# A change to a kernel

A Trainium2 kernel in raw Bass. Each change is traced through the code before it is run; then its result is given, and at the end why.

## The inputs

From the reference program:

~~~python
kernel_name = 'mk_seq_preln_d1_jaxref_r8_6dc7f8'
~~~

The reference program's inputs, by name, type and shape:

~~~text
L0_attn_x: float32 [32, 256, 128]
L0_attn_conv_w: float32 [3, 128]
L0_attn_W_bc: float32 [128, 32]
L0_attn_b_bc: float32 [32]
L0_attn_W_dt: float32 [128, 8]
L0_attn_b_dt: float32 [8]
L0_attn_W_dtp: float32 [8, 128]
L0_attn_b_dtp: float32 [128]
L0_attn_A_log: float32 [128, 16]
L0_attn_Dcoeff: float32 [128]
L0_ffn_ln1_g: float32 [128]
L0_ffn_ln1_b: float32 [128]
L0_ffn_w1: float32 [512, 128]
L0_ffn_b1: float32 [512]
L0_ffn_ln2_g: float32 [512]
L0_ffn_ln2_b: float32 [512]
L0_ffn_w2: float32 [128, 512]
L0_ffn_b2: float32 [128]
~~~

## The kernel

This version passes the check below. Parts that the changes do not touch are left out, as marked.

~~~python
from contextlib import ExitStack
import concourse.bass as bass
import concourse.mybir as mybir
F32 = mybir.dt.float32
BF16 = mybir.dt.bfloat16
ALU = mybir.AluOpType
ACT = mybir.ActivationFunctionType
AX = mybir.AxisListType
P = 128
SEQ = 256
NSTATE = 16
DSUB = P // NSTATE
CHUNK = 512
NB = CHUNK // SEQ
TT = CHUNK // P
QUAD = 4
BLOCKS = P // DSUB
PAIRS = BLOCKS // 2
ROUNDS_I = BLOCKS // QUAD
# ... lines 20 to 28 stand in the diff
for _name, _n in (("conv", 3), ("bB", 1), ("bC", 1), ("bdtp", 1), ("D", 1), ("g1", 1), ("lb1", 1),
                  ("b1", HC), ("g2", HC), ("lb2", HC), ("Alog", BLOCKS),
                  ("wB", P), ("wC", P), ("w1T", HID), ("w2T", HID)):
# ... lines 32 to 42 stand in the diff
        self.base, self.i = base, i
    def __add__(self, n):
        return Item(self.base + n, self.i)
    def times(self, per, plus):
        v = per * self.base + plus
        return v if self.i is None else self.i * (2 * per) + v
# ... lines 49 to 51 left out
def wait(eng, sem, value):
    if isinstance(value, int) and value <= 0:
        return
    eng.wait_ge(sem, value)
def preln_ssm_ffn(nc, x, cols, dt_rows, b2_row, out, n_chunks):
    ctx = ExitStack()
    def sb(name, shape, dt=F32):
        return ctx.enter_context(nc.sbuf_tensor(name, shape, dt))
    def pb(name):
        return ctx.enter_context(nc.psum_tensor(name, [P, CHUNK], F32))
    def sem(name):
        return ctx.enter_context(nc.semaphore(name))
    with ctx:
        consts = sb("consts", [P, NCOLS])
        dtw = sb("dtw", [8, 2 * P + 1])
        b2r = sb("b2r", [1, P])
        ident = sb("ident", [P, P])
# ... lines 69 to 75 stand in the diff
        diag_conv = sb("diag_conv", [P, 3, P])
        diag_D = sb("diag_D", [P, P])
        neg_a = sb("neg_a", [P, BLOCKS])
        w_pre = sb("w_pre", [P, P])
        b_pre = sb("b_pre", [P, 1])
# ... lines 81 to 84 left out
        w1g = sb("w1g", [P, HID])
# ... lines 86 to 89 left out
        const_row = sb("const_row", [P, P])
        def col(name):
            a, n = COLS[name]
            return consts[:, a:a + n]
        xf = sb("xf", [P, 2, TT, P])
        xb = sb("xb", [P, 2, TT, P])
# ... lines 96 to 99 left out
        zT = sb("zT", [P, 2, NB, SEQ + 2])
        u = sb("u", [P, CHUNK])
        B_rep = sb("B_rep", [P, 2, CHUNK])
        C_rep = sb("C_rep", [P, 2, CHUNK])
        relu_pre = sb("relu_pre", [P, CHUNK])
        abs_pre = sb("abs_pre", [P, CHUNK])
        exp_pre = sb("exp_pre", [P, CHUNK])
        ln_pre = sb("ln_pre", [P, CHUNK])
        drive_in = sb("drive_in", [P, 2, CHUNK])
# ... lines 109 to 115 stand in the diff
        stats_b = sb("stats_b", [P, TT, 6])
        mom_b = sb("mom_b", [P, 7, TT])
        rstd_b = sb("rstd_b", [P, TT])
        zz = sb("zz", [P, TT, P])
        zzT = sb("zzT", [P, CHUNK])
        x2c = sb("x2c", [P, TT, P])
        hid = sb("hid", [P, HC, CHUNK])
# ... lines 123 to 135 stand in the diff
        s_pe = sem("pe_setup")
        s_act = sem("act_setup")
        s_xf = [sem("xf_loaded0"), sem("xf_loaded1")]
# ... lines 139 to 142 left out
        s_ztps, s_zt, s_conv, s_u = sem("zT_psum"), sem("zT_ready"), sem("conv_psum"), sem("u_ready")
        s_preps, s_bps, s_cps = sem("pre_psum"), sem("B_psum"), sem("C_psum")
        s_abs, s_exp, s_ln = sem("abs_ready"), sem("exp_ready"), sem("ln_ready")
        s_b, s_c = sem("B_ready"), sem("C_ready")
        s_dt, s_dtx = sem("dt_ready"), sem("dtx_ready")
        s_hi, s_mid, s_rest, s_lo = sem("hi_ready"), sem("mid_ready"), sem("rest_ready"), sem("lo_ready")
        s_dps, s_ips = sem("dt_spread"), sem("dtx_spread")
        s_decay, s_driven, s_state = sem("decay_ready"), sem("driven_ready"), sem("state_ready")
        s_gated, s_sum, s_skip = sem("gated_ready"), sem("quad_summed"), sem("skip_term")
        s_y, s_ytps, s_x2 = sem("y_ready"), sem("yT_psum"), sem("x2_ready")
        s_bstat, s_brstd, s_zz = sem("back_stats"), sem("back_rstd"), sem("zz_ready")
        s_zztps, s_zzt = sem("zzT_psum"), sem("zzT_ready")
        s_h1, s_gelu, s_sq = sem("hidden_psum"), sem("gelu_ready"), sem("square_ready")
        s_x2c, s_h2, s_h2c = sem("x2_const_ready"), sem("ffnT_psum"), sem("ffnT_ready")
        s_sums, s_sumsc, s_means, s_otps = sem("sums_psum"), sem("sums_ready"), sem("means_psum"), sem("ffn_psum")
        s_tstat, s_trstd, s_res = sem("tail_stats"), sem("tail_rstd"), sem("result_ready")
# ... lines 159 to 161 left out
        def chunk(view, item):
            if item.i is None:
                return view[item.base]
# ... lines 165 to 181 stand in the diff
        def _(sp):
            for q in (0, 1):
                sp.sem_inc(s_out[q], 16)
            def load_front(h):
                q = h.base % 2
                wait(sp, s_z, h.times(1, -1))
                sp.dma_start(xf[:, q], chunk(x_v, h)).then_inc(s_xf[q], 16)
            sp.dma_start(consts[:, :], cols).then_inc(s_consts, 16)
            sp.dma_start(dtw[:, :], dt_rows).then_inc(s_consts, 16)
# ... lines 191 to 198 stand in the diff
                    wait(sp, s_zz, h.times(1, -1))
                    sp.dma_start(xb[:, q], chunk(x_v, h)).then_inc(s_xb[q], 16)
                if live(s, COEF):
                    h = s + 1
                    qh = h.base % 2
                    wait(sp, s_ips, h.times(BLOCKS, -BLOCKS))
                    for part, ready in enumerate((s_hi, s_mid, s_lo)):
                        wait(sp, ready, h.times(1, 1))
                        for j in range(QUAD):
                            sp.dma_start(stacked[32 * part:32 * part + 32, qh, j],
                                         parts[32 * j:32 * j + 32, part]).then_inc(s_stack[qh], 16)
# ... lines 210 to 217 left out
        def _(pool):
# ... lines 219 to 238 left out
            for n in range(NSTATE):
                for i in range(ROUNDS_I):
                    a = 32 * i + DSUB * i
                    w = flat[:, a:a + DSUB]
                    last = g.affine_select(out=w, in_=w, compare_op=ALU.not_equal, fill=1.0,
                                           base=-DSUB * n, pattern=[[-1, DSUB]], channel_multiplier=1)
                last.then_inc(s_pool, 1)
# ... lines 246 to 252 stand in the diff
                    g.tensor_tensor(rstd_f[:, :], mom_f[:, 6], minus_half[:, :], ALU.pow).then_inc(s_frstd, 1)
                def rstd_back():
                    wait(pool, s_bstat, h_b.times(5, 5))
                    wait(pool, s_zz, h_b.times(1, 0))
                    g.tensor_tensor(rstd_b[:, :], mom_b[:, 6], minus_half[:, :], ALU.pow).then_inc(s_brstd, 1)
# ... lines 258 to 268 stand in the diff
                    if live(s, SCAN):
                        wait(pool, s_state, s.times(BLOCKS, 2 * pair + 2))
                        if pair % 2 == 0:
                            wait(pool, s_sum, s.times(ROUNDS_I, pair // 2 + 1 - 4))
                        if pair == 0:
                            wait(pool, s_c, s.times(1, 1))
                        g.tensor_tensor(
                            gated[:, pair // 2, 2 * (pair % 2):2 * (pair % 2) + 2, :],
# ... lines 277 to 302 stand in the diff
            a.activation(neg_a[:, :], col("Alog"), ACT.Exp).then_inc(s_act, 1)
            act.wait_ge(s_act, 1)
            a.activation(neg_a[:, :], neg_a[:, :], ACT.Copy, scale=-1.0).then_inc(s_act, 1)
            act.wait_ge(s_act, 2)
            def step(s):
                q = s.base % 2
                h_f, h_c, h_b, h_t = s + FRONT, s + COEF, s + BACK, s + TAIL
# ... lines 310 to 322 stand in the diff
                def pre_ln():
                    wait(act, s_exp, h_c.times(1, 1))
                    a.activation(ln_pre[:, :], exp_pre[:, :], ACT.Ln, bias=1.0).then_inc(s_ln, 1)
# ... lines 326 to 336 stand in the diff
                        wait(act, s_stack[1 - qc], (h_c + -1).halves(16 * 12, 16 * 12))
                    a.copy(parts[:, 0], drive_in[:, :, :]).then_inc(s_hi, 1)
                def mid_part():
                    wait(act, s_rest, h_c.times(1, 1))
                    a.copy(parts[:, 1], rest[:, :, :]).then_inc(s_mid, 1)
                def copy_y():
                    wait(act, s_sum, h_b.times(ROUNDS_I, ROUNDS_I))
                    wait(act, s_ytps, h_b.times(1, 0))
                    a.copy(y_sb[:, :], y_ps[:, :]).then_inc(s_y, 1)
                def copy_zT():
                    wait(act, s_ztps, h_f.times(1, 1))
                    wait(act, s_skip, h_f.times(1, -1))
                    wait(act, s_dtx, h_f.times(1, -1))
# ... lines 350 to 367 stand in the diff
                    a.activation(hid_sq[:, 2 * n:2 * n + 2], hid[:, 2 * n:2 * n + 2],
                                 ACT.Square).then_inc(s_sq, 1)
                def copy_ffnT():
                    wait(act, s_h2, h_t.times(1, 1))
                    wait(act, s_otps, h_t.times(1, 0))
                    a.copy(ffnT[:, :], side[1][:, :]).then_inc(s_h2c, 1)
# ... lines 374 to 416 stand in the diff
            steps(act, rest_of_setup, step)
        @block.vector
        def _(dve):
            v = nc.vector
            done = [0]
            def link(ins):
# ... lines 423 to 430 stand in the diff
            for n in range(3):
                link(v.tensor_scalar(diag_conv[:, n], ident[:, :], col("conv")[:, n:n + 1], None, ALU.mult))
            link(v.tensor_scalar(diag_D[:, :], ident[:, :], col("D"), None, ALU.mult))
# ... lines 434 to 443 stand in the diff
                link(v.scalar_tensor_tensor(wtmp[:, :, :], w_raw, -1.0, w_raw, ALU.mult, ALU.max))
                link(v.reduce_sum(wsum[:, :], wtmp[:, :, :], AX.X))
                dve.wait_ge(s_pe, 2)
# ... lines 447 to 453 stand in the diff
                link(v.tensor_scalar(wq[:, :, :], wtmp[:, :, :], -1.0, RINT, ALU.max, ALU.add))
                link(v.tensor_scalar(wtmp[:, :, :], wq[:, :, :], RINT, None, ALU.subtract))
                for m in range(2):
                    last = v.scalar_tensor_tensor(wq[:, m], wtmp[:, m], wscale[:, m:m + 1], w_raw[:, m],
# ... lines 458 to 461 left out
                for c in range(HC):
                    v.tensor_scalar(w2g[:, c], wq[:, 1, c * P:(c + 1) * P], col("g2")[:, c:c + 1], None, ALU.mult)
                    last = v.tensor_scalar(lb2m[:, c], ones[:, :], col("lb2")[:, c:c + 1], None, ALU.mult)
# ... lines 465 to 468 left out
                for c in range(HC):
                    last = v.tensor_tensor(w2c[:, c], w2g[:, c], y_ps[:, P:2 * P], ALU.subtract)
                link(last)
# ... lines 472 to 492 stand in the diff
                    v.tensor_tensor(m[:, 1], stats[:, :, 1], stats[:, :, 4], ALU.subtract)
                    v.tensor_tensor(m[:, 2], stats[:, :, 2], stats[:, :, 5], ALU.add).then_inc(done, 1)
                    wait(dve, done, h.times(per, 2))
                    v.tensor_scalar(m[:, 4], m[:, 0], 0.5, None, ALU.mult)
                    v.scalar_tensor_tensor(m[:, 3], m[:, 1], 0.25, m[:, 1], ALU.mult, ALU.mult).then_inc(done, 1)
                    wait(dve, done, h.times(per, 3))
                    v.scalar_tensor_tensor(m[:, 5], m[:, 2], 1.0 / P, m[:, 3], ALU.mult, ALU.add).then_inc(done, 1)
                    wait(dve, done, h.times(per, 4))
                    v.tensor_scalar(m[:, 6], m[:, 5], scale, plus, ALU.mult, ALU.add).then_inc(done, 1)
                def norm_stats():
                    wait(dve, s_xf[qn], h_n.halves(16, 16))
                    for n in range(TT):
                        last = v.bn_stats(stats_f[:, n], xf[:, qn, n])
                    last.then_inc(s_fstat, 1)
                    moments(stats_f, mom_f, s_fstat, h_n, 1.0, EPS)
                def norm_z():
                    wait(dve, s_frstd, h_n.times(1, 1))
                    wait(dve, s_ztps, h_n.times(1, 0))
                    for n in range(TT):
                        last = v.tensor_scalar(z[:, n], xf[:, qn, n], mom_f[:, 4, n:n + 1], rstd_f[:, n:n + 1],
                                               ALU.subtract, ALU.mult)
# ... lines 514 to 531 stand in the diff
                        last = v.bn_stats(stats_b[:, n], xb[:, qb, n])
                    last.then_inc(s_bstat, 1)
                    moments(stats_b, mom_b, s_bstat, h_b, 1.0 + EPS, EPS * EPS)
                def back_zz():
                    wait(dve, s_brstd, h_b.times(1, 1))
                    wait(dve, s_zztps, h_b.times(1, 0))
                    for n in range(TT):
                        last = v.tensor_scalar(zz[:, n], xb[:, qb, n], mom_b[:, 4, n:n + 1], rstd_b[:, n:n + 1],
# ... lines 540 to 561 stand in the diff
                    drive_block(s, 0)
                for k in range(BLOCKS):
                    if live(s, SCAN):
                        if k < BLOCKS - 1:
                            drive_block(s, k + 1)
# ... lines 567 to 586 stand in the diff
            mm = nc.tensor.matmul
            pe.wait_ge(s_consts, 48)
            mm(y_ps[:, 0:P], dtw[:, 0:P], dtw[:, P:2 * P], start=True, stop=True)
            mm(y_ps[:, P:P + 1], dtw[:, P:2 * P], dtw[:, 2 * P:2 * P + 1], start=True, stop=True).then_inc(s_pe, 1)
            pe.wait_ge(s_pool, 2 + PARTS + NSTATE)
            pe.wait_ge(s_dve, SETUP_FIRST)
            def rest_of_setup():
                pe.wait_ge(s_dve, SETUP_FIRST + 2)
                mm(y_ps[:, 0:2], ones[:, :], wsum[:, :], start=True, stop=True).then_inc(s_pe, 1)
                pe.wait_ge(s_dve, SETUP_DVE - 3)
# ... lines 597 to 602 left out
                mm(y_ps[:, 2 * P:3 * P], ones[0:1, :], b2r[:, :], start=False, stop=True).then_inc(s_pe, 1)
                pe.wait_ge(s_dve, SETUP_DVE)
            def step(s):
                q = s.base % 2
                h_f, h_c, h_b, h_t = s + FRONT, s + COEF, s + BACK, s + TAIL
                qf = h_f.base % 2
                def spread_block(k):
# ... lines 610 to 621 stand in the diff
                    for j in range(QUAD):
                        last = mm(y_ps[32 * j:32 * j + 32, :], gather[:, i], gated[:, i, j],
                                  start=False, stop=(i == ROUNDS_I - 1), skip_group_check=True)
                    last.then_inc(s_sum, 1)
                def skip_term():
# ... lines 627 to 757 stand in the diff
    import concourse.bacc as bacc
    from concourse.bass_utils import run_bass_kernel_spmd
# ... lines 760 to 790 left out
~~~

## The check

Each version is built for the chip and then run in the instruction-level simulator with its race detector on. The run must end, and the outputs must be finite and agree with the reference within bounds. A version can fail by a data race, a semaphore race, a deadlock, NaN or inf, wrong values, a read of memory that it has not written, or a refusal by the build. The simulator fills memory that was never written with NaN and refuses most reads of bytes that still belong to an earlier tile. The race detector takes semaphore waits and drains, with what follows from them, as order. Queue order serves between TensorE's matmuls and transposes, except in the row-tile case below; on another engine it does not order a compute instruction's write after an earlier compute instruction's read, whatever the distance. It also counts as data races, when nothing orders them, two engines on one PSUM bank and 32-partition quadrant, reads included; two matmuls from different row tiles of one tiling mode into one bank and quadrant; and two Pool instructions in which different Q7 cores both read or both write the same 16 partitions, the cores being counted from each operand's start partition. A wait on an engine's compute instruction covers its earlier compute instructions. Most reads of SBUF or PSUM bytes last written under another tensor's name are refused, padding included.

## Change 1, to the kernel above

~~~diff
--- before.py
+++ after.py
@@ -20,9 +20,10 @@
 HID = 512
 HC = HID // P
 PARTS = 3
-DECAY_BANKS = 3
+DRIVE_BANKS = 3
+DECAYS = 4
 EPS = 1e-5
-SETUP_FIRST, SETUP_DVE = 9, 24
+SETUP_FIRST, SETUP_DVE = 7, 22
 RINT = 1.5 * 2.0 ** 23
 COLS = {}
 _at = 0
@@ -32,11 +33,11 @@
     COLS[_name] = (_at, _n)
     _at += _n
 NCOLS = _at
-def decay_bank(k):
-    return k % DECAY_BANKS if k < BLOCKS - 1 else 1
-def decay_before(k):
+def drive_bank(k):
+    return k % DRIVE_BANKS if k < BLOCKS - 1 else 1
+def drive_before(k):
     for back in range(1, BLOCKS + 1):
-        if decay_bank((k - back) % BLOCKS) == decay_bank(k):
+        if drive_bank((k - back) % BLOCKS) == drive_bank(k):
             return back
 class Item:
     def __init__(self, base, i=None):
@@ -69,7 +70,6 @@
         ones = sb("ones", [P, P])
         avg = sb("avg", [P, P])
         pick_sum = sb("pick_sum", [P, 2, 32])
-        pick_row = sb("pick_row", [P, 2])
         minus_half = sb("minus_half", [P, TT])
         spread = sb("spread", [P, ROUNDS_I, P], BF16)
         gather = sb("gather", [P, ROUNDS_I, 32])
@@ -109,7 +109,7 @@
         rest = sb("rest", [P, 2, CHUNK])
         parts = sb("parts", [P, PARTS, 2, CHUNK], BF16)
         stacked = sb("stacked", [P, 2, QUAD, 2, CHUNK], BF16)
-        driven = sb("driven", [P, 4, CHUNK])
+        decay = sb("decay", [P, DECAYS, CHUNK])
         state = sb("state", [P, 4, 2, CHUNK])
         gated = sb("gated", [P, 4, QUAD, CHUNK])
         y_sb = sb("y_sb", [P, CHUNK])
@@ -123,13 +123,13 @@
         hid_sq = sb("hid_sq", [P, HC, CHUNK])
         ffnT = sb("ffnT", [P, CHUNK])
         sums = sb("sums", [P, CHUNK])
-        mom_t = sb("mom_t", [P, 4, TT])
+        mom_t = sb("mom_t", [P, 5, TT])
         rstd_t = sb("rstd_t", [P, TT])
         ob = sb("ob", [P, 2, TT, P])
-        decay = [pb(f"decay{n}") for n in range(DECAY_BANKS)]
-        inflow = [pb(f"inflow{n}") for n in range(2)]
+        dt_ps = pb("dt_ps")
+        driven = [pb(f"driven{n}") for n in range(DRIVE_BANKS)]
         y_ps = pb("y_ps")
-        side = [pb("side0"), pb("side1")]
+        side = [pb("side0"), pb("side1"), pb("side2")]
         s_consts = sem("consts_loaded")
         s_pool = sem("pool_setup")
         s_dve = sem("dve_setup")
@@ -165,17 +165,17 @@
             return view[bass.ds(item.times(1, 0), 1)].rearrange("c p n d -> p (c n) d")
         def live(s, stage):
             return s.i is not None or 0 <= s.base + stage <= LAST
-        NORM, FRONT, COEF, SCAN, BACK, TAIL = 3, 2, 1, 0, -1, -2
+        FRONT, COEF, SCAN, BACK, TAIL = 2, 1, 0, -1, -2
         def steps(eng, setup_rest, step):
-            for s in (-3, -2, -1):
+            for s in (-2, -1):
                 step(Item(s))
             setup_rest()
             for s in (0, 1):
                 step(Item(s))
-            with eng.Fori(0, (n_chunks - 6) // 2) as i:
+            with eng.Fori(0, (n_chunks - 4) // 2) as i:
                 for par in (0, 1):
                     step(Item(2 + par, i))
-            for s in range(n_chunks - 4, n_chunks + 2):
+            for s in range(n_chunks - 2, n_chunks + 2):
                 step(Item(s))
         block = ctx.enter_context(nc.Block())
         @block.sync
@@ -191,8 +191,8 @@
             sp.dma_start(b2r[:, :], b2_row).then_inc(s_consts, 16)
             def step(s):
                 q = s.base % 2
-                if live(s, NORM):
-                    load_front(s + NORM)
+                if live(s, FRONT):
+                    load_front(s + FRONT)
                 if live(s, SCAN):
                     h = s
                     wait(sp, s_x2c, h.times(1, -1))
@@ -246,7 +246,7 @@
                 pool.wait_ge(s_pool, 3 + PARTS + n)
             def step(s):
                 q = s.base % 2
-                h_n, h_c, h_b, h_t = s + NORM, s + COEF, s + BACK, s + TAIL
+                h_n, h_c, h_b, h_t = s + FRONT, s + COEF, s + BACK, s + TAIL
                 def rstd_norm():
                     wait(pool, s_fstat, h_n.times(5, 5))
                     wait(pool, s_z, h_n.times(1, 0))
@@ -258,11 +258,9 @@
                 def rstd_tail():
                     wait(pool, s_tstat, h_t.times(4, 4))
                     wait(pool, s_res, h_t.times(1, 0))
-                    g.tensor_tensor(rstd_t[:, :], mom_t[:, 3], minus_half[:, :], ALU.pow).then_inc(s_trstd, 1)
-                def residue():
-                    wait(pool, s_hi, h_c.times(1, 1))
-                    g.tensor_tensor(rest[:, :, :], drive_in[:, :, :], parts[:, 0], ALU.subtract).then_inc(s_rest, 1)
+                    g.tensor_tensor(rstd_t[:, :], mom_t[:, 4], minus_half[:, :], ALU.pow).then_inc(s_trstd, 1)
                 def low_part():
+                    wait(pool, s_rest, h_c.times(1, 1))
                     wait(pool, s_mid, h_c.times(1, 1))
                     g.tensor_tensor(parts[:, 2], rest[:, :, :], parts[:, 1], ALU.subtract).then_inc(s_lo, 1)
                 for pair in range(PAIRS):
@@ -277,26 +275,25 @@
                             state[:, pair % 4, :, :],
                             C_rep[:, q, :].unsqueeze(1).broadcast_to([P, 2, CHUNK]),
                             ALU.mult).then_inc(s_gated, 1)
-                    if pair == 3 and live(s, COEF):
-                        residue()
+                    if pair == 0 and live(s, TAIL):
+                        wait(pool, s_res, h_t.times(1, 0))
+                        wait(pool, s_x2, h_t.times(1, 1))
+                        g.tensor_tensor(x2c[:, :, :], xb[:, q],
+                                        const_row[:, :].unsqueeze(1).broadcast_to([P, TT, P]),
+                                        ALU.add).then_inc(s_x2c, 1)
+                    if pair == 1 and live(s, FRONT):
+                        rstd_norm()
                     if pair == 3 and live(s, BACK):
                         rstd_back()
                     if pair == 4 and live(s, COEF):
                         low_part()
-                    if pair == 5 and live(s, TAIL):
+                    if pair == 6 and live(s, TAIL):
                         rstd_tail()
-                    if pair == 6 and live(s, NORM):
-                        rstd_norm()
-                    if pair == 7 and live(s, BACK):
-                        wait(pool, s_res, h_b.times(1, 0))
-                        wait(pool, s_x2, h_b.times(1, 1))
-                        g.tensor_tensor(x2c[:, :, :], xb[:, h_b.base % 2],
-                                        const_row[:, :].unsqueeze(1).broadcast_to([P, TT, P]),
-                                        ALU.add).then_inc(s_x2c, 1)
             steps(pool, lambda: pool.wait_ge(s_dve, SETUP_DVE), step)
         @block.scalar
         def _(act):
             a = nc.scalar
+            HIDDEN_BANK = (1, 2, 0, 1)
             EXP_LN = "natural_log_exp_and_others"
             act.preload_act_table_set(EXP_LN)
             act.wait_ge(s_consts, 48)
@@ -310,13 +307,15 @@
                 qf, qc = h_f.base % 2, h_c.base % 2
                 def exp_block(k):
                     wait(act, s_dps, s.times(BLOCKS, k + 1))
-                    v = decay[decay_bank(k)][:, :].rearrange("p (b t) -> p b t", b=NB)[:, :, 1:]
-                    a.activation(v, v, ACT.Exp, scale=neg_a[:, k:k + 1]).then_inc(s_decay, 1)
+                    wait(act, s_state, s.times(BLOCKS, k + 1 - DECAYS))
+                    starts = lambda v: v.rearrange("p (b t) -> p b t", b=NB)[:, :, 1:]
+                    a.activation(starts(decay[:, k % DECAYS]), starts(dt_ps[:, :]), ACT.Exp,
+                                 scale=neg_a[:, k:k + 1]).then_inc(s_decay, 1)
                 def pre_parts():
                     wait(act, s_preps, h_c.times(1, 1))
                     wait(act, s_dt, h_c.times(1, 0))
-                    a.activation(relu_pre[:, :], side[0][:, :], ACT.Relu, bias=b_pre[:, 0:1])
-                    a.activation(abs_pre[:, :], side[0][:, :], ACT.Abs, bias=b_pre[:, 0:1]).then_inc(s_abs, 1)
+                    a.activation(relu_pre[:, :], side[2][:, :], ACT.Relu, bias=b_pre[:, 0:1])
+                    a.activation(abs_pre[:, :], side[2][:, :], ACT.Abs, bias=b_pre[:, 0:1]).then_inc(s_abs, 1)
                 def pre_exp():
                     wait(act, s_abs, h_c.times(1, 1))
                     a.activation(exp_pre[:, :], abs_pre[:, :], ACT.Exp, scale=-1.0).then_inc(s_exp, 1)
@@ -326,11 +325,11 @@
                 def copy_B():
                     wait(act, s_bps, h_c.times(1, 1))
                     wait(act, s_driven, h_c.times(BLOCKS, -BLOCKS))
-                    a.activation(B_rep[:, qc], side[1][:, :], ACT.Identity, bias=col("bB")).then_inc(s_b, 1)
+                    a.activation(B_rep[:, qc], side[0][:, :], ACT.Identity, bias=col("bB")).then_inc(s_b, 1)
                 def copy_C():
                     wait(act, s_cps, h_c.times(1, 1))
                     wait(act, s_gated, h_c.times(PAIRS, -PAIRS))
-                    a.activation(C_rep[:, qc], side[0][:, :], ACT.Identity, bias=col("bC")).then_inc(s_c, 1)
+                    a.activation(C_rep[:, qc], side[1][:, :], ACT.Identity, bias=col("bC")).then_inc(s_c, 1)
                 def hi_part():
                     wait(act, s_dtx, h_c.times(1, 1))
                     if h_c.i is not None or h_c.base > 0:
@@ -350,18 +349,18 @@
                     a.copy(zT[:, qf, :, 1:SEQ + 1],
                            side[0][:, :].rearrange("p (b t) -> p b t", b=NB)).then_inc(s_zt, 1)
                 def copy_zzT():
-                    wait(act, s_zztps, h_b.times(1, 1))
-                    wait(act, s_h1, h_b.times(HC, 0))
+                    wait(act, s_zztps, h_t.times(1, 1))
+                    wait(act, s_h1, h_t.times(HC, 0))
                     a.copy(zzT[:, :], side[1][:, :]).then_inc(s_zzt, 1)
                 def silu():
-                    wait(act, s_conv, h_f.times(1, 1))
-                    wait(act, s_cps, h_f.times(1, 0))
+                    wait(act, s_conv, h_c.times(1, 1))
+                    wait(act, s_cps, h_c.times(1, 0))
                     a.activation(u[:, :], side[0][:, :], ACT.Silu).then_inc(s_u, 1)
                 def gelu(c):
-                    wait(act, s_h1, h_b.times(HC, c + 1))
+                    wait(act, s_h1, h_t.times(HC, c + 1))
                     if c == 0:
-                        wait(act, s_sums, h_b.times(1, 0))
-                    a.activation(hid[:, c], side[(c + 1) % 2][:, :], ACT.Gelu,
+                        wait(act, s_sums, h_t.times(1, 0))
+                    a.activation(hid[:, c], side[HIDDEN_BANK[c]][:, :], ACT.Gelu,
                                  bias=bias1[:, c:c + 1]).then_inc(s_gelu, 1)
                 def square(n):
                     wait(act, s_gelu, h_t.times(HC, 2 * n + 2))
@@ -374,43 +373,43 @@
                 def copy_sums():
                     wait(act, s_sums, h_t.times(1, 1))
                     wait(act, s_means, h_t.times(1, 0))
-                    a.copy(sums[:, :], side[1][:, :]).then_inc(s_sumsc, 1)
+                    a.copy(sums[:, :], side[0][:, :]).then_inc(s_sumsc, 1)
                 for k in range(BLOCKS):
                     if live(s, SCAN):
                         exp_block(k)
-                    if live(s, TAIL) and k in (1, 2):
-                        square(k - 1)
+                    if k == 0 and live(s, TAIL):
+                        copy_zzT()
+                    if k == 2:
+                        if live(s, COEF):
+                            silu()
+                        if live(s, TAIL):
+                            for c in range(HC):
+                                gelu(c)
+                        act.preload_act_table_set(EXP_LN)
+                    if live(s, TAIL):
+                        if k in (4, 5):
+                            square(k - 4)
+                        if k == 8:
+                            copy_ffnT()
+                        if k == 10:
+                            copy_sums()
+                    if k == 5 and live(s, BACK):
+                        copy_y()
                     if live(s, COEF):
-                        if k == 3:
+                        if k == 6:
                             pre_parts()
-                        if k == 4:
+                        if k == 7:
                             pre_exp()
                             copy_B()
-                        if k == 5:
+                        if k == 8:
                             pre_ln()
+                        if k == 9:
+                            hi_part()
+                        if k == 11:
                             copy_C()
-                        if k == 7:
-                            hi_part()
-                        if k == 10:
                             mid_part()
-                    if k == 5 and live(s, BACK):
-                        copy_y()
-                    if k == 7 and live(s, TAIL):
-                        copy_ffnT()
-                    if k == 9 and live(s, TAIL):
-                        copy_sums()
-                    if k == 12 and live(s, FRONT):
+                    if k == 14 and live(s, FRONT):
                         copy_zT()
-                    if k == 15:
-                        if live(s, BACK):
-                            copy_zzT()
-                        if live(s, FRONT):
-                            silu()
-                        if live(s, BACK):
-                            for c in range(HC):
-                                gelu(c)
-                        if live(s, FRONT) or live(s, BACK):
-                            act.preload_act_table_set(EXP_LN)
             def rest_of_setup():
                 act.wait_ge(s_dve, SETUP_DVE)
             act.wait_ge(s_dve, SETUP_FIRST)
@@ -423,8 +422,7 @@
                 done[0] += 1
                 ins.then_inc(s_dve, 1)
                 dve.wait_ge(s_dve, done[0])
-            for n in range(DECAY_BANKS):
-                v.memset(decay[n][:, :], 0.0)
+            v.memset(decay[:, :, :], 0.0)
             link(v.memset(zT[:, :, :, :], 0.0))
             dve.wait_ge(s_consts, 48)
             dve.wait_ge(s_pool, 2)
@@ -434,10 +432,6 @@
             dve.wait_ge(s_pe, 1)
             link(v.tensor_copy(w_pre[:, :], y_ps[:, 0:P]))
             link(v.tensor_tensor(b_pre[:, :], y_ps[:, P:P + 1], col("bdtp"), ALU.add))
-            link(v.reduce_sum(pick_row[:, 1:2],
-                              ident[:, :].rearrange("p (c r) -> p c r", r=32)[:, :, 16:32], AX.XY))
-            link(v.tensor_scalar(pick_row[:, 0:1], pick_row[:, 1:2], -1.0 / (16 * HID), 1.0 / (16 * HID),
-                                 ALU.mult, ALU.add))
             assert done[0] == SETUP_FIRST
             def rest_of_setup():
                 w_raw = consts[:, COLS["w1T"][0]:COLS["w1T"][0] + 2 * HID].rearrange("p (a n) -> p a n", a=2)
@@ -447,7 +441,6 @@
                 link(v.tensor_scalar(wscale[:, 0:2], y_ps[:, 0:2], 1.0 / (HID * P), 1e-5, ALU.mult, ALU.max))
                 link(v.reciprocal(wscale[:, 2:4], wscale[:, 0:2]))
                 link(v.reciprocal(wscale[:, 0:2], wscale[:, 2:4]))
-                v.tensor_scalar(pick_row[:, 1:2], pick_row[:, 1:2], 1.0 / (16 * HID), None, ALU.mult)
                 for m in range(2):
                     last = v.tensor_scalar(wtmp[:, m], w_raw[:, m], wscale[:, 2 + m:3 + m], 1.0, ALU.mult, ALU.min)
                 link(last)
@@ -472,21 +465,21 @@
                 assert done[0] == SETUP_DVE, done
             def step(s):
                 q = s.base % 2
-                h_n, h_c, h_b, h_t = s + NORM, s + COEF, s + BACK, s + TAIL
+                h_n, h_c, h_b, h_t = s + FRONT, s + COEF, s + BACK, s + TAIL
                 qn, qc, qb, qt = (h.base % 2 for h in (h_n, h_c, h_b, h_t))
                 def drive_block(m, k):
                     wait(dve, s_ips, m.times(BLOCKS, k + 1))
                     if k == 0:
                         wait(dve, s_b, m.times(1, 1))
-                    v.tensor_tensor(driven[:, k % 4], inflow[k % 2][:, :], B_rep[:, m.base % 2],
+                    v.tensor_tensor(driven[drive_bank(k)][:, :], driven[drive_bank(k)][:, :], B_rep[:, m.base % 2],
                                     ALU.mult).then_inc(s_driven, 1)
                 def scan_block(k):
                     wait(dve, s_decay, s.times(BLOCKS, k + 1))
                     wait(dve, s_driven, s.times(BLOCKS, k + 1))
                     if k % 2 == 0:
                         wait(dve, s_gated, s.times(PAIRS, k // 2 + 1 - 4))
-                    v.tensor_tensor_scan(state[:, (k // 2) % 4, k % 2], decay[decay_bank(k)][:, :],
-                                         driven[:, k % 4], 0.0, ALU.mult, ALU.add).then_inc(s_state, 1)
+                    v.tensor_tensor_scan(state[:, (k // 2) % 4, k % 2], decay[:, k % DECAYS],
+                                         driven[drive_bank(k)][:, :], 0.0, ALU.mult, ALU.add).then_inc(s_state, 1)
                 def moments(stats, m, done, h, scale, plus, per=5):
                     wait(dve, done, h.times(per, 1))
                     v.tensor_tensor(m[:, 0], stats[:, :, 1], stats[:, :, 4], ALU.add)
@@ -514,18 +507,21 @@
                     last.then_inc(s_z, 1)
                 def dt_parts():
                     wait(dve, s_ln, h_c.times(1, 1))
-                    wait(dve, s_rest, h_c.times(1, 0))
                     wait(dve, s_zt, h_c.times(1, 1))
                     v.tensor_tensor(drive_in[:, 0], relu_pre[:, :], ln_pre[:, :], ALU.add).then_inc(s_dt, 1)
                     wait(dve, s_dt, h_c.times(1, 1))
                     v.tensor_tensor(drive_in[:, 1].rearrange("p (b t) -> p b t", b=NB),
                                     drive_in[:, 0].rearrange("p (b t) -> p b t", b=NB),
                                     zT[:, qc, :, 1:SEQ + 1], ALU.mult).then_inc(s_dtx, 1)
+                def residue():
+                    wait(dve, s_hi, h_c.times(1, 1))
+                    wait(dve, s_lo, h_c.times(1, 0))
+                    v.tensor_tensor(rest[:, :, :], drive_in[:, :, :], parts[:, 0], ALU.subtract).then_inc(s_rest, 1)
                 def back_residual():
                     wait(dve, s_ytps, h_b.times(1, 1))
                     wait(dve, s_xb[qb], h_b.halves(16, 16))
                     v.tensor_tensor(xb[:, qb], xb[:, qb],
-                                    side[0][:, :].rearrange("p (n d) -> p n d", n=TT),
+                                    side[2][:, :].rearrange("p (n d) -> p n d", n=TT),
                                     ALU.add).then_inc(s_x2, 1)
                     wait(dve, s_x2, h_b.times(1, 1))
                     for n in range(TT):
@@ -540,22 +536,24 @@
                                                ALU.subtract, ALU.mult)
                     last.then_inc(s_zz, 1)
                 def tail_stats():
-                    means = side[0][:, 0:2 * TT].rearrange("p (n c) -> p n c", c=2)
+                    groups = side[2][:, :].rearrange("p (n c w r) -> p w n c r", n=TT, c=HC, w=2)[:, :, :, :, 0]
                     wait(dve, s_means, h_t.times(1, 1))
-                    v.tensor_copy(mom_t[:, 0], means[:, :, 0]).then_inc(s_tstat, 1)
+                    v.reduce_sum(mom_t[:, 0:2], groups, AX.X).then_inc(s_tstat, 1)
                     wait(dve, s_tstat, h_t.times(4, 1))
-                    v.tensor_tensor(mom_t[:, 1], mom_t[:, 0], mom_t[:, 0], ALU.mult).then_inc(s_tstat, 1)
+                    v.scalar_tensor_tensor(mom_t[:, 2], mom_t[:, 0], 1.0 / HID ** 2, mom_t[:, 0],
+                                           ALU.mult, ALU.mult).then_inc(s_tstat, 1)
                     wait(dve, s_tstat, h_t.times(4, 2))
-                    v.tensor_tensor(mom_t[:, 2], means[:, :, 1], mom_t[:, 1], ALU.subtract).then_inc(s_tstat, 1)
+                    v.scalar_tensor_tensor(mom_t[:, 3], mom_t[:, 1], 1.0 / HID, mom_t[:, 2],
+                                           ALU.mult, ALU.subtract).then_inc(s_tstat, 1)
                     wait(dve, s_tstat, h_t.times(4, 3))
-                    v.tensor_scalar(mom_t[:, 3], mom_t[:, 2], 0.0, EPS, ALU.max, ALU.add).then_inc(s_tstat, 1)
+                    v.tensor_scalar(mom_t[:, 4], mom_t[:, 3], 0.0, EPS, ALU.max, ALU.add).then_inc(s_tstat, 1)
                 def tail_result():
                     wait(dve, s_x2c, h_t.times(1, 1))
                     wait(dve, s_out[qt], h_t.halves(16, 16))
                     wait(dve, s_otps, h_t.times(1, 1))
                     wait(dve, s_trstd, h_t.times(1, 1))
                     for n in range(TT):
-                        last = v.scalar_tensor_tensor(ob[:, qt, n], side[1][:, n * P:(n + 1) * P],
+                        last = v.scalar_tensor_tensor(ob[:, qt, n], side[2][:, n * P:(n + 1) * P],
                                                       rstd_t[:, n:n + 1], x2c[:, n], ALU.mult, ALU.add)
                     last.then_inc(s_res, 1)
                 if s.i is None and s.base == 0:
@@ -567,20 +565,22 @@
                         scan_block(k)
                     if k == BLOCKS - 1 and live(s, SCAN) and live(s + 1, SCAN):
                         drive_block(s + 1, 0)
-                    if k == 5 and live(s, COEF):
+                    if k == 2 and live(s, FRONT):
+                        norm_stats()
+                    if k == 5 and live(s, FRONT):
+                        norm_z()
+                    if k == 6 and live(s, COEF):
                         dt_parts()
                     if k == 7 and live(s, BACK):
                         back_residual()
-                    if k == 9 and live(s, TAIL):
-                        tail_stats()
+                    if k == 8 and live(s, COEF):
+                        residue()
                     if k == 10 and live(s, BACK):
                         back_zz()
                     if k == 12 and live(s, TAIL):
+                        tail_stats()
+                    if k == 15 and live(s, TAIL):
                         tail_result()
-                    if k == 13 and live(s, NORM):
-                        norm_stats()
-                    if k == 15 and live(s, NORM):
-                        norm_z()
             steps(dve, rest_of_setup, step)
         @block.tensor
         def _(pe):
@@ -610,12 +610,11 @@
                     i, j = k // QUAD, k % QUAD
                     if k == 0:
                         wait(pe, s_stack[q], s.halves(16 * 12, 16 * 12))
-                    wait(pe, s_state, s.times(BLOCKS, k + 1 - decay_before(k)))
-                    mm(decay[decay_bank(k)][:, :].rearrange("p (b t) -> p b t", b=NB)[:, :, 1:],
-                       spread[0:96, i], stacked[0:96, q, j, 0].rearrange("p (b t) -> p b t", b=NB)[:, :, 1:],
+                    wait(pe, s_decay, s.times(BLOCKS, k))
+                    mm(dt_ps[:, :], spread[0:96, i], stacked[0:96, q, j, 0],
                        start=True, stop=True).then_inc(s_dps, 1)
-                    wait(pe, s_driven, s.times(BLOCKS, k + 1 - 2))
-                    mm(inflow[k % 2][:, :], spread[0:96, i], stacked[0:96, q, j, 1],
+                    wait(pe, s_state, s.times(BLOCKS, k + 1 - drive_before(k)))
+                    mm(driven[drive_bank(k)][:, :], spread[0:96, i], stacked[0:96, q, j, 1],
                        start=True, stop=True).then_inc(s_ips, 1)
                 def sum_quad(m, i):
                     wait(pe, s_gated, m.times(PAIRS, 2 * i + 2))
@@ -627,131 +626,141 @@
                     wait(pe, s_y, s.times(1, 0))
                     mm(y_ps[:, :].rearrange("p (b t) -> p b t", b=NB), diag_D[:, :], zT[:, q, :, 1:SEQ + 1],
                        start=True, stop=False, skip_group_check=True).then_inc(s_skip, 1)
+                def convolve():
+                    wait(pe, s_zt, h_c.times(1, 1))
+                    for n in range(3):
+                        last = mm(side[0][:, :].rearrange("p (b t) -> p b t", b=NB), diag_conv[:, n],
+                                  zT[:, h_c.base % 2, :, n:n + SEQ], start=(n == 0), stop=(n == 2))
+                    last.then_inc(s_conv, 1)
+                def first(c):
+                    if c == 0:
+                        wait(pe, s_zzt, h_t.times(1, 1))
+                    elif c == 1:
+                        wait(pe, s_res, h_t.times(1, 0))
+                        if live(s, BACK + 0) and not live(s, TAIL - 1):
+                            wait(pe, s_x2, h_b.times(1, 0))
+                    elif c == 2:
+                        if live(s, COEF):
+                            wait(pe, s_u, h_c.times(1, 1))
+                        wait(pe, s_sumsc, h_t.times(1, 0))
+                    else:
+                        wait(pe, s_gelu, h_t.times(HC, 1))
+                    mm(side[(1, 2, 0, 1)[c]][:, :], w1g[:, c * P:(c + 1) * P], zzT[:, :],
+                       start=True, stop=True).then_inc(s_h1, 1)
                 def pre():
                     wait(pe, s_u, h_c.times(1, 1))
-                    wait(pe, s_gelu, h_c.times(HC, -3 * HC + 4))
-                    mm(side[0][:, :], w_pre[:, :], u[:, :], start=True, stop=True).then_inc(s_preps, 1)
+                    if live(s, TAIL):
+                        wait(pe, s_gelu, h_t.times(HC, 2))
+                    elif live(s, BACK - 1 + 1):
+                        wait(pe, s_x2, h_b.times(1, 0))
+                    mm(side[2][:, :], w_pre[:, :], u[:, :], start=True, stop=True).then_inc(s_preps, 1)
                 def fill_B():
-                    wait(pe, s_gelu, h_c.times(HC, -3 * HC + 3))
-                    mm(side[1][:, :], col("wB"), u[:, :], start=True, stop=True).then_inc(s_bps, 1)
-                def fill_C():
-                    wait(pe, s_abs, h_c.times(1, 1))
-                    mm(side[0][:, :], col("wC"), u[:, :], start=True, stop=True).then_inc(s_cps, 1)
-                def second(half):
-                    if half == 0:
-                        wait(pe, s_gelu, h_t.times(HC, HC))
-                        if live(s, COEF):
-                            wait(pe, s_b, h_c.times(1, 1))
-                    for c in (2 * half, 2 * half + 1):
+                    wait(pe, s_u, h_c.times(1, 1))
+                    if live(s, TAIL):
+                        wait(pe, s_gelu, h_t.times(HC, 3))
+                    mm(side[0][:, :], col("wB"), u[:, :], start=True, stop=True).then_inc(s_bps, 1)
+                def second():
+                    wait(pe, s_gelu, h_t.times(HC, HC))
+                    for c in range(HC):
                         last = mm(side[1][:, :], w2c[:, c], hid[:, c], start=(c == 0), stop=(c == HC - 1))
-                    if half == 1:
-                        last.then_inc(s_h2, 1)
+                    last.then_inc(s_h2, 1)
                 def transpose_y():
                     wait(pe, s_y, h_b.times(1, 1))
                     if live(s, COEF):
-                        wait(pe, s_c, h_c.times(1, 1))
-                    for n in range(TT):
-                        last = nc.tensor.transpose(side[0][:, n * P:(n + 1) * P], y_sb[:, n * P:(n + 1) * P], ident[:, :])
+                        wait(pe, s_abs, h_c.times(1, 1))
+                    elif live(s, TAIL):
+                        wait(pe, s_gelu, h_t.times(HC, 2))
+                    for n in range(TT):
+                        last = nc.tensor.transpose(side[2][:, n * P:(n + 1) * P], y_sb[:, n * P:(n + 1) * P], ident[:, :])
                     last.then_inc(s_ytps, 1)
                 def hidden_sums():
                     wait(pe, s_sq, h_t.times(2, 2))
-                    wait(pe, s_h2c, h_t.times(1, 1))
+                    if live(s, COEF):
+                        wait(pe, s_b, h_c.times(1, 1))
                     for n, src in enumerate((hid, hid_sq)):
                         for c in range(HC):
-                            last = mm(side[1][32 * c:32 * c + 32, :], pick_sum[:, n], src[:, c],
+                            last = mm(side[0][32 * c:32 * c + 32, :], pick_sum[:, n], src[:, c],
                                       start=(n == 0), stop=(n == 1), skip_group_check=True)
                     last.then_inc(s_sums, 1)
-                def hidden_means():
+                def fill_C():
+                    wait(pe, s_u, h_c.times(1, 1))
+                    if live(s, TAIL):
+                        wait(pe, s_h2c, h_t.times(1, 1))
+                    mm(side[1][:, :], col("wC"), u[:, :], start=True, stop=True).then_inc(s_cps, 1)
+                def transpose_sums():
                     wait(pe, s_sumsc, h_t.times(1, 1))
                     if live(s, BACK):
                         wait(pe, s_x2, h_b.times(1, 1))
                     for n in range(TT):
-                        last = mm(side[0][:, 2 * n:2 * n + 2], sums[:, n * P:(n + 1) * P], pick_row[:, :],
-                                  start=True, stop=True)
+                        last = nc.tensor.transpose(side[2][:, n * P:(n + 1) * P], sums[:, n * P:(n + 1) * P], ident[:, :])
                     last.then_inc(s_means, 1)
-                def transpose_ffn():
-                    wait(pe, s_h2c, h_t.times(1, 1))
-                    for n in range(TT):
-                        last = nc.tensor.transpose(side[1][:, n * P:(n + 1) * P], ffnT[:, n * P:(n + 1) * P], ident[:, :])
-                    last.then_inc(s_otps, 1)
                 def transpose_z():
                     wait(pe, s_z, h_f.times(1, 1))
                     if live(s, TAIL):
-                        wait(pe, s_tstat, h_t.times(4, 3))
-                    elif live(s, BACK):
-                        wait(pe, s_x2, h_b.times(1, 1))
+                        wait(pe, s_sumsc, h_t.times(1, 1))
                     elif live(s, COEF):
-                        wait(pe, s_c, h_c.times(1, 1))
+                        wait(pe, s_b, h_c.times(1, 1))
                     for n in range(TT):
                         last = nc.tensor.transpose(side[0][:, n * P:(n + 1) * P], z[:, n], ident[:, :])
                     last.then_inc(s_ztps, 1)
-                def convolve():
-                    wait(pe, s_zt, h_f.times(1, 1))
-                    for n in range(3):
-                        last = mm(side[0][:, :].rearrange("p (b t) -> p b t", b=NB), diag_conv[:, n],
-                                  zT[:, qf, :, n:n + SEQ], start=(n == 0), stop=(n == 2))
-                    last.then_inc(s_conv, 1)
                 def transpose_zz():
                     wait(pe, s_zz, h_b.times(1, 1))
-                    if live(s, TAIL):
-                        wait(pe, s_res, h_t.times(1, 1))
-                    elif live(s, COEF):
-                        wait(pe, s_b, h_c.times(1, 1))
+                    if live(s, COEF):
+                        wait(pe, s_c, h_c.times(1, 1))
+                    elif live(s, TAIL):
+                        wait(pe, s_h2c, h_t.times(1, 1))
                     for n in range(TT):
                         last = nc.tensor.transpose(side[1][:, n * P:(n + 1) * P], zz[:, n], ident[:, :])
                     last.then_inc(s_zztps, 1)
-                def first(h, c):
-                    if c == 0:
-                        wait(pe, s_zzt, h.times(1, 1))
-                    elif c == 1:
-                        if live(h, FRONT - BACK):
-                            wait(pe, s_u, (h + (FRONT - BACK)).times(1, 1))
-                        else:
-                            wait(pe, s_tstat, h.times(4, 0))
-                    else:
-                        wait(pe, s_gelu, h.times(HC, c - 1))
-                    mm(side[(c + 1) % 2][:, :], w1g[:, c * P:(c + 1) * P], zzT[:, :],
-                       start=True, stop=True).then_inc(s_h1, 1)
+                def transpose_ffn():
+                    wait(pe, s_h2c, h_t.times(1, 1))
+                    wait(pe, s_tstat, h_t.times(4, 1))
+                    for n in range(TT):
+                        last = nc.tensor.transpose(side[2][:, n * P:(n + 1) * P], ffnT[:, n * P:(n + 1) * P], ident[:, :])
+                    last.then_inc(s_otps, 1)
                 for k in range(BLOCKS):
                     if live(s, SCAN):
                         spread_block(k)
-                    if k <= 2 and live(s, TAIL):
-                        first(h_t, k + 1)
-                    if live(s, COEF):
+                    if k == 0 and live(s, COEF):
+                        convolve()
+                    if k == 1 and live(s, BACK):
+                        sum_quad(h_b, 2)
+                    if live(s, TAIL):
                         if k == 2:
-                            pre()
+                            first(0)
                         if k == 3:
-                            fill_B()
+                            first(1)
+                            first(2)
                         if k == 4:
-                            fill_C()
-                    if k == 3 and live(s, BACK):
+                            first(3)
+                    if k == 4 and live(s, BACK):
                         sum_quad(h_b, 3)
-                    if live(s, TAIL) and k in (5, 6):
-                        second(k - 5)
-                    if k == 6 and live(s, BACK):
-                        transpose_y()
+                    if k == 5 and live(s, COEF):
+                        pre()
+                    if k == 6 and live(s, COEF):
+                        fill_B()
+                    if k == 6 and live(s, TAIL):
+                        second()
                     if k == 7 and live(s, SCAN):
                         skip_term()
-                    if k == 8 and live(s, TAIL):
-                        hidden_sums()
+                    if k == 8 and live(s, BACK):
+                        transpose_y()
                     if k == 8 and live(s, SCAN):
                         sum_quad(s, 0)
                     if k == 9 and live(s, TAIL):
-                        hidden_means()
-                    if k == 10 and live(s, TAIL):
-                        transpose_ffn()
-                    if k == 11 and live(s, FRONT):
-                        transpose_z()
+                        hidden_sums()
+                    if k == 10 and live(s, COEF):
+                        fill_C()
+                    if k == 12 and live(s, TAIL):
+                        transpose_sums()
                     if k == 12 and live(s, SCAN):
                         sum_quad(s, 1)
                     if k == 13 and live(s, FRONT):
-                        convolve()
-                    if k == 14 and live(s, BACK):
+                        transpose_z()
+                    if k == 15 and live(s, BACK):
                         transpose_zz()
-                    if k == 15 and live(s, SCAN):
-                        sum_quad(s, 2)
-                    if k == 15 and live(s, BACK):
-                        first(h_b, 0)
+                    if k == 15 and live(s, TAIL):
+                        transpose_ffn()
             steps(pe, rest_of_setup, step)
 def kernel(**inputs):
     import numpy as np
~~~

### Trace

1. The hunks in order.
   - Constants: `DRIVE_BANKS = 3`, `DECAYS = 4`, `SETUP_FIRST, SETUP_DVE = 7, 22`; helpers renamed to `drive_bank` and `drive_before`.
   - Buffers: `pick_row` goes; `driven` moves to three PSUM tensors, `decay` to SBUF `[P, 4, CHUNK]`; `mom_t` has 5 rows; PSUM is `dt_ps`, `driven` x3, `y_ps`, `side` x3.
   - Stages: NORM disappears, and `steps` runs -2, -1, setup, 0, 1, a loop from 2, then n-2 to n+1.
   - SP: `load_front` uses FRONT.
   - Pool: `residue` leaves; `x2c` is at pair 0, `rstd_norm` 1, `rstd_back` 3, `low_part` 4, `rstd_tail` 6.
   - ACT: `exp_block` reads `dt_ps` and writes `decay`; `silu`, the four `gelu` and `copy_zzT` move to later stages, at new k.
   - DVE: memset of `decay`, two setup links fewer, in-place drive, `residue`, new `tail_stats`, new positions.
   - PE: `spread_block` waits change, and all the side-bank work is moved.

2. PSUM space: 1 + 3 + 1 + 3 = 8 tensors of 512 fp32, 2 KiB each, which fill exactly the 8 banks the Trainium skill (PSUM page) gives. This closes.

3. Setup counts: the two removed `link` calls on `pick_row` precede `assert done[0] == SETUP_FIRST`, so 9 becomes 7 and 24 becomes 22. The removed third `pick_row` line was unlinked. PE waits for `SETUP_FIRST + 2`, which after two links in the rest is `wsum`. The relative waits hold.

4. Is `decay` column 0 written before the scan reads it? `v.memset(decay[:, :, :], 0.0)` precedes a linked memset, and ACT waits for `SETUP_FIRST`. `exp_block` writes columns 1 onward of each sequence. Column 0 stays 0. This closes.

5. Driven banks: k = 12, 13, 14, 15 take banks 0, 1, 2, 1. `drive_before(0)` is 4, so PE waits `s_state` >= 16s - 3, which is scan 12 of the previous step. `drive_before(1)` is 2, giving 16s, scan 15. `drive_before(15)` is 2, giving 16s + 14, scan 13. Each reader of the bank is finished before reuse. The in-place multiply has one PSUM input and an fp32 output, legal for VectorE. The scan waits for `s_driven`.

6. `dt_ps` is a single bank. PE has `wait(pe, s_decay, s.times(BLOCKS, k))` before matmul k, so exp k-1 has read it. ACT has `wait(act, s_state, s.times(BLOCKS, k + 1 - DECAYS))` before writing slot k % 4, so scan k-4 is done. No overlap remains. The cost is that PE block k cannot be issued before exp k-1 completes; steps 9 and 10 use this.

7. Statistics: `sums` columns transposed give index n*128 + 32c + 16w + r. `groups` takes r = 0 and reduces c, giving `[P, 2, TT]`, the shape of `mom_t[:, 0:2]`. Then sum²/HID² and sumsq/HID minus it. Four `s_tstat` increments match `h_t.times(4, 4)`. The algebra closes.

8. Does `first(1)` at s = 2 overwrite `side[2]` while DVE still reads chunk 0 there? In the loop `live` is always true, so the extra `s_x2` wait is skipped and `s_res` waits for 0. However, PE had waited for `s_zz` of chunk 0 in `transpose_zz` at step 1, and `back_zz` follows `back_residual` on DVE. A wait on an engine's compute instruction covers its earlier compute instructions, so this closes.

9. Prologue, s = -1, 0 and 1: TAIL is not live, so ACT at k = 2 runs at most `silu`. That waits for `s_conv`, from `convolve` at PE k = 0. Exp 3 then follows, and PE block 4 gets its `s_decay`. `pre` waits for `s_u`, issued by ACT after the previous step's `pre_parts`, so `side[2]` is free. `fill_B` waits for `s_u` before reusing `side[0]`; `transpose_z` waits for `s_b`. For `drive_in`, `mid_part` waits for `s_rest` before ACT issues the next `s_ln`, which DVE awaits. No race or stall appears here.

10. Step s = 2, the first with TAIL live (h_t = 0). ACT in order:
    - k = 0: `exp_block(0)`, `copy_zzT`, which raises `s_zzt` to 1.
    - k = 1: `exp_block(1)`.
    - k = 2: `exp_block(2)`, so `s_decay` reaches 32 + 3 = 35; then `silu`, then `for c in range(HC): gelu(c)`.
    - k = 3: `exp_block(3)`, which would raise `s_decay` to 36.

    PE in order:
    - k = 2: `spread_block(2)` needs `s_decay` 34, then `first(0)` raises `s_h1` to 1.
    - k = 3: `spread_block(3)` needs 35, which exp 2 provides; then `first(1)` and `first(2)`, the latter after `s_u` from `silu`. `s_h1` is 3.
    - k = 4: `spread_block(4)` first, with `wait(pe, s_decay, s.times(BLOCKS, k))` = 36; only then `first(3)`.

    Can ACT reach exp 3? `gelu(3)` has `wait(act, s_h1, h_t.times(HC, c + 1))` = 4. The fourth `s_h1` increment comes only from `first(3)`, under `if k == 4`, behind `spread_block(4)`.

11. Does anything else raise these counts? `s_decay` is incremented in `exp_block` alone, and `s_h1` in `first` alone. The Trainium skill (overview page) says each engine has its own instruction stream with semaphores between them, so a blocked wait holds later instructions of that stream. PE stands at `s_decay` >= 36 with 35 reached; ACT stands at `s_h1` >= 4 with 3 reached. Each needs the instruction behind the other's wait. The cycle does not depend on timing.

12. Could the old structure's slack survive elsewhere? `dt_ps` has one bank and the wait is k, not k minus a bank count, so PE may lead ACT by one block only. The four decay slots are downstream of the exp and give PE no further lead.

13. Remaining places. `drive_block(s + 1, 0)` before `tail_result` on DVE is safe: PE's k = 15 work needs `s_zz`, `s_c`, `s_h2c` and `s_tstat` 1, all available earlier. `x2c` at pool pair 0 needs `s_res` of the previous tail, also obtainable. The SP stack copies come before the left-out lines 210 to 217. None alters step 10.

14. Weighing: space, setup counts, bank reuse and statistics all close, and the prologue shows no earlier race. The PE-ACT cycle at s = 2 is certain on every schedule, so the forecast is that the run stops there with PE waiting for exp 3 and ACT waiting for the fourth hidden matmul.

Verdict before the run: it deadlocks (chance of passing: 3 in 100).

### Result

The version deadlocked.

~~~text
DeadlockException: Deadlock detected!
simulate(): machine quiescent with 13 timeline(s) still parked — deadlock:
  Core 0: ACT waits for PE, PE waits for ACT.
  The program has branches, so an instruction said to be still to come may never run.
  Core 0: ACT is stuck at I-1006 (Activation, kernel.py:363): hidden_psum (Sem150) is 3 and must be >= 4. PE I-2984 (Matmult, kernel.py:648) adds 1 on each pass of its loop, and PE is stuck in that loop at I-2999; 23 more instructions would add to it.
  Core 0: PE is stuck at I-2999 (Matmult, kernel.py:614): decay_ready (Sem136) is 35 and must be >= 36. ACT I-959 (Activation, kernel.py:312) adds 1 on each pass of its loop, and ACT is stuck in that loop at I-1006; 63 more instructions would add to it.
  Core 0: DVE is stuck at I-1934 (TensorTensor, kernel.py:
~~~

## Trying a fix

Step 10 found this: ACT's `hidden_psum` at 3 of 4 is `gelu(3)`, PE's `decay_ready` at 35 of 36 is `spread_block(4)`. A repair can issue `first(3)` before that block; moving it to PE's k = 3 leaves the activation order alone.

~~~diff
--- before.py
+++ after.py
@@ -732,5 +732,4 @@
                             first(1)
                             first(2)
-                        if k == 4:
                             first(3)
                     if k == 4 and live(s, BACK):
~~~

`first(3)` now waits only for `gelu(0)`, which needs `first(0)`; the fourth `s_h1` then frees `gelu(3)` and exp 3. Counts and space stay the same, and `s_gelu` still guards `side[1]`. The risk is a later fault hidden so far, in the side banks or the tail statistics. The printed waits of k = 4 to 15 and of the last steps show no further cycle, so passing is likely. Chance of passing: 85 in 100.

The patched version passed the check.

The run confirms the cure: the cycle at s = 2 is gone, and no fault hidden behind it shows, though the patched version was not run on a chip. Moving `first(3)` adds no wait. `spread_block(4)` still needs exp 3, which stands behind all four gelus on ACT. The printed code shows no second place with this slip.

## Why change 1 failed

The rule follows from the code's waits and the Trainium skill's account of one instruction stream per engine: an increment that stands behind a wait in its own stream cannot help to satisfy that wait.

The earlier kernel let PE wait on `s_state` and `s_driven`, not on the exp just before. Its `first(h_t, 1..3)` stood behind `spread_block(0..2)`, which needed no exp of the new step. A chip would hang too: the cycle is in the program's semaphores and independent of timing.

The trace in hindsight. Step 10 decided it, and steps 11 and 12 hold with it: no other increment and no slack in the banks breaks the cycle. Step 8's argument stands on the code, since PE's earlier `s_zz` wait covers `back_residual`; the patched version keeps those lines and passes. Step 7 takes the contents of `pick_sum` from left-out lines; the patched version keeps that code and passes.

To carry over. When a group of waits is moved within one engine's stream, or a buffer that lets another engine run ahead shrinks, check that every increment the group needs is issued before its engine waits, directly or through other engines, for an increment that stands behind the group.
